# A change to a kernel

A Trainium2 kernel in raw Bass. Each change is traced through the code before it is run; then its result is given, and at the end why.

## The inputs

From the reference program:

~~~python
kernel_name = 'mk_perceiver_d1_seqx_r8_0be8db'
~~~

The reference program's inputs, by name, type and shape:

~~~text
x: float32 [1, 64, 512]
ctx_4096: float32 [1, 6272, 512]
L0_xattn_Wq: float32 [512, 4096]
L0_xattn_bq: float32 [4096]
L0_xattn_Wkv: float32 [512, 2048]
L0_xattn_bkv: float32 [2048]
L0_xattn_Wo: float32 [4096, 512]
L0_xattn_bo: float32 [512]
L0_attn_codes_attn: int32 [4, 512, 512]
L0_attn_scales_attn: float32 [4, 512, 8]
L0_attn_codes_gu: int32 [2, 1792, 512]
L0_attn_scales_gu: float32 [2, 1792, 8]
L0_attn_codes_down: int32 [512, 1792]
L0_attn_scales_down: float32 [512, 28]
L0_attn_lora_A_h: float32 [6, 16, 512]
L0_attn_lora_A_down: float32 [16, 1792]
L0_attn_lora_B_attn: float32 [4, 512, 16]
L0_attn_lora_B_gu: float32 [2, 1792, 16]
L0_attn_lora_B_down: float32 [512, 16]
L0_ffn_W_base: float32 [512, 512]
L0_ffn_b_base: float32 [512]
L0_ffn_enc0: float32 [32, 512]
L0_ffn_enc1: float32 [8, 512]
L0_ffn_coefs0: float32 [3, 512, 32]
L0_ffn_coefs1: float32 [3, 512, 8]
L0_ffn_mask0: bool [3, 512, 32]
L0_ffn_mask1: bool [3, 512, 8]
~~~

## The kernel

This version passes the check below. Parts that the changes do not touch are left out, as marked.

~~~python
from contextlib import ExitStack
import numpy as np
import concourse.bass as bass
from concourse import mybir
ALU = mybir.AluOpType
ACT = mybir.ActivationFunctionType
AX_X = mybir.AxisListType.X
F32 = mybir.dt.float32
F32R = mybir.dt.float32r
I32 = mybir.dt.int32
U16 = mybir.dt.uint16
U8 = mybir.dt.uint8
BF16 = mybir.dt.bfloat16
P = 128
HID = 512
KT = HID // P
TOK = 64
KEYS = 6272
D = 128
NKV = 8
G = 4
NH = NKV * G
ROWS = G * TOK
RT = ROWS // P
CT = 7
CHUNK = CT * P
NCH = KEYS // CHUNK
HALF = CHUNK // 2
SCALE = float(1.0 / np.sqrt(D))
FFN = 1792
FT = FFN // P
RANK = 16
R0, R1, NEXP = 32, 8, 3
RR = R0 + R1
QBLK = 64
NF4 = [-1.0, -0.6961928009986877, -0.5250730514526367, -0.39491748809814453, -0.28444138169288635,
       -0.18477343022823334, -0.09105003625154495, 0.0, 0.07958029955625534, 0.16093020141124725,
       0.24611230194568634, 0.33791524171829224, 0.44070982933044434, 0.5626170039176941,
       0.7229568362236023, 1.0]
TW = 512
def lines_above():
    return [(NF4[p + 1] - NF4[p], NF4[p] - (NF4[p + 1] - NF4[p]) * p) for p in (8, 10, 12, 14)]
def lines_below():
    slopes = [NF4[p] - NF4[p + 1] for p in (0, 2, 4)] + [(NF4[5] - NF4[7]) / 2.0]
    return [(a, -NF4[p] - a * p) for a, p in zip(slopes, (0, 2, 4, 6))]
LINES = lines_above() + lines_below()
ATT_TILES = 4 * KT
GU_COLS = 2 * FFN // TW
GU_TILES = KT * GU_COLS
NT = ATT_TILES + GU_TILES + FT
EXTRA = NT - NCH * NKV
PIECE = CHUNK // 4
PIECES = KT * (CHUNK // PIECE)
PAIR_PIECES = (5, 5, 5, 1)
EPS = 1e-5
HIGHEST = 3.0e38
def split_matmuls(nc, out, hi, lo, rhi, rlo, start=True, stop=True):
    nc.tensor.matmul(out, hi, rhi, start=start, stop=False)
    nc.tensor.matmul(out, hi, rlo, start=False, stop=False)
    return nc.tensor.matmul(out, lo, rhi, start=False, stop=stop)
def wait_apart(eng, sem, value, passed):
    eng.wait_ge(sem, value)
    eng.sem_inc(passed, 1)
def perceiver_block(nc, x, ctx_t, wq, bq, wkv, bk, bv, wo, bo, codes, scales, lora_a, lora_a_down, lora_b,
                    lora_b_down, w_base, b_base, enc, coefs, mask, fourier, ident_in, out):
    with ExitStack() as top:
        def sem(name):
            return top.enter_context(nc.semaphore(name))
        where = {}
        def sb(stack, name, shape, dt):
            handle = stack.enter_context(nc.sbuf_tensor(name, shape, dt))
            where[name] = nc.sbuf_base - 4 * int(np.prod(shape[1:]))
            return handle
        def psum(stack, name, shape):
            return stack.enter_context(nc.psum_tensor(name, shape, F32))
        weights = nc.dram_tensor("expanded_weights", [NT - EXTRA, P, TW], F32).ap()
        four_dram = nc.dram_tensor("folded_fourier", [RR, HID], F32).ap()
        ident = sb(top, "ident", [P, P], F32)
# ... lines 79 to 87 left out
        bk_sb = sb(phase1, "bk_sb", [P, NKV], F32)
        even_hi = sb(phase1, "ctx_even_hi", [P, KT, CHUNK], F32R)
        even_lo = sb(phase1, "ctx_even_lo", [P, KT, CHUNK], F32R)
        prologue(nc, ctx_t, x, wq, bq, wkv, bk, bv, coefs, mask, fourier, ident_in, ident, acc, denom, mins,
                 bv_sb, bk_sb, four_dram, wkv_hi, wkv_lo, q_hi, q_lo, even_hi, even_lo, sem, sb, psum)
        attention_and_tail(nc, ctx_t, codes, scales, weights, wo, bo, lora_a, lora_a_down, lora_b, lora_b_down, w_base,
                           b_base, enc, out, x, four_dram, ident, acc, denom, mins, bk_sb, bv_sb, wkv_hi, wkv_lo,
                           q_hi, q_lo, even_hi, even_lo, where, sem, sb, psum)
        phase1.close()
def prologue(nc, ctx_t, x, wq, bq, wkv, bk, bv, coefs, mask, fourier, ident_in, ident, acc, denom, mins, bv_sb,
             bk_sb, four_dram, wkv_hi, wkv_lo, q_hi, q_lo, ctx_hi, ctx_lo, sem, sb, psum):
    STAGES = 3
    WQ_SLOTS = 4
    NG = NH // 8
    CTX_LOADS = KT // 2
    with ExitStack() as st:
        x_sb = sb(st, "x_in_sb", [TOK, HID], F32)
        w_four = sb(st, "w_four_out", [RR, HID], F32)
        xhat = sb(st, "xhat0", [TOK, HID], F32)
        stats = sb(st, "stats0", [TOK, 6], F32)
        mv = sb(st, "mv0", [TOK, 4], F32)
        xt = sb(st, "xt0", [P, KT, TOK], F32)
        bq_sb = sb(st, "bq_sb", [P, NH], F32)
# ... lines 111 to 130 left out
        def staged(n):
            slot = n % STAGES
            if n < KT:
                return wkv[:, n], stage[:, slot], wkv_hi[:, n], wkv_lo[:, n]
            k = 2 * (n - KT)
            place = stage[:, slot, 0:2 * CHUNK].rearrange("p (k c) -> p k c", k=2)
            return ctx_t[0, k:k + 2].rearrange("k p c -> p k c"), place, ctx_hi[:, k:k + 2], ctx_lo[:, k:k + 2]
        LOADS = KT + CTX_LOADS
        block = st.enter_context(nc.Block())
        @block.sync
        def _(sp):
            sp.dma_start(x_sb[:], x).then_inc(x_in, 16)
            sp.dma_start(ident[:], ident_in).then_inc(x_in, 16)
            for g in range(NG * 2):
                if g == 2:
                    for dst, src in ((bq_sb, bq), (bk_sb, bk), (bv_sb, bv)):
                        sp.dma_start(dst[:], src).then_inc(vecs_in, 16)
                if g >= WQ_SLOTS:
                    sp.wait_ge(q_psum, g - WQ_SLOTS + 1)
                sp.dma_start(wq_sb[:, g % WQ_SLOTS], wq[:, :, g * TW:(g + 1) * TW]).then_inc(
                    wq_in[g % WQ_SLOTS], 16)
            sp.wait_ge(folded_out, 1)
            sp.dma_start(four_dram, w_four[:]).then_inc(four_stored, 16)
            sp.wait_ge(four_stored, 16)
        @block.scalar
        def _(act):
            def load(n):
                src, place, _, _ = staged(n)
                act.dma_start(place, src).then_inc(stage_in[n % STAGES], 16)
            load(0)
            act.wait_ge(var_ready, 1)
            nc.scalar.activation(mv[:, 3:4], mv[:, 2:3], ACT.Sqrt).then_inc(std_ready, 1)
            for n in range(1, STAGES):
                load(n)
            for n in range(LOADS):
                _, place, hi, _ = staged(n)
                act.wait_ge(stage_in[n % STAGES], 16 * (n // STAGES + 1))
                nc.scalar.activation(hi, place, ACT.Copy).then_inc(stage_rounded, 1)
                if n >= 1 and n - 1 + STAGES < LOADS:
                    act.wait_ge(stage_split, n)
                    load(n - 1 + STAGES)
        @block.gpsimd
        def _(pool):
            pool.dma_start(co[:], coefs).then_inc(coef_in, 16)
            pool.dma_start(mk[:], mask).then_inc(coef_in, 16)
            pool.dma_start(four[:], fourier).then_inc(four_in, 16)
            pool.wait_ge(coef_in, 32)
            nc.gpsimd.tensor_copy(cm[:], mk[:]).then_inc(masked, 1)
            pool.wait_ge(masked, 1)
            nc.gpsimd.tensor_tensor(cm[:], cm[:], co[:], ALU.mult).then_inc(masked, 1)
            pool.wait_ge(masked, 2)
            nc.gpsimd.tensor_tensor(ws[:], cm[:, :, 0, :], cm[:, :, 1, :], ALU.add).then_inc(masked, 1)
            pool.wait_ge(masked, 3)
            nc.gpsimd.tensor_tensor(ws[:], ws[:], cm[:, :, 2, :], ALU.add).then_inc(summed, 1)
            nc.gpsimd.memset(acc[:], 0.0)
            nc.gpsimd.memset(denom[:], 0.0)
            nc.gpsimd.memset(mins[:], HIGHEST)
        @block.vector
        def _(dve):
            dve.wait_ge(x_in, 32)
            nc.vector.bn_stats(stats[:], x_sb[:]).then_inc(ln_step, 1)
            dve.wait_ge(ln_step, 1)
            nc.vector.bn_aggr(mv[:, 0:2], stats[:]).then_inc(ln_step, 1)
            dve.wait_ge(ln_step, 2)
            nc.vector.tensor_scalar(mv[:, 2:3], mv[:, 1:2], EPS, None, ALU.add).then_inc(var_ready, 1)
            dve.wait_ge(std_ready, 1)
            nc.vector.reciprocal(mv[:, 2:3], mv[:, 3:4]).then_inc(ln_step, 1)
            dve.wait_ge(ln_step, 3)
            nc.vector.tensor_scalar(xhat[:], x_sb[:], mv[:, 0:1], mv[:, 2:3], ALU.subtract,
                                    ALU.mult).then_inc(xhat_ready, 1)
            dve.wait_ge(xt_psum, 1)
            nc.vector.tensor_copy(xt[:], p_x[:]).then_inc(xt_ready, 1)
            dve.wait_ge(vecs_in, 48)
            def split_stage(n):
                _, place, hi, lo = staged(n)
                dve.wait_ge(stage_rounded, n + 1)
                nc.vector.tensor_tensor(lo, place, hi.bitcast(F32), ALU.subtract).then_inc(stage_split, 1)
            def finish_queries(g):
                dve.wait_ge(q_psum, 2 * g + 2)
                heads = q_f[:, g % 2].rearrange("p (h t) -> p h t", h=8)
                nc.vector.tensor_tensor(heads, p_q[:, g % 2].rearrange("p (h t) -> p h t", h=8),
                                        bq_sb[:, 8 * g:8 * g + 8].unsqueeze(2).broadcast_to([P, 8, TOK]),
                                        ALU.add).then_inc(q_biased, 1)
                dve.wait_ge(q_biased, g + 1)
                two = slice(2 * g, 2 * g + 2)
                q3 = q_f[:, g % 2].rearrange("p (h r) -> p h r", h=2)
                nc.vector.tensor_copy(q_hi[:, two], q3).then_inc(q_rounded, 1)
                dve.wait_ge(q_rounded, g + 1)
                nc.vector.tensor_tensor(q_lo[:, two], q3, q_hi[:, two].bitcast(F32), ALU.subtract)
            for n in range(LOADS):
                split_stage(n)
                if n % 2 == 1:
                    finish_queries(n // 2)
                if n == 0:
                    dve.wait_ge(folded, 1)
                    nc.vector.tensor_scalar(w_four[:], p_w[:], 0.5, None, ALU.mult).then_inc(folded_out, 1)
            finish_queries(NG - 1)
        @block.tensor
        def _(pe):
            pe.wait_ge(xhat_ready, 1)
            for k in range(KT):
                t = nc.tensor.transpose(p_x[:, k, :], xhat[:, k * P:(k + 1) * P], ident[0:TOK, 0:TOK])
            t.then_inc(xt_psum, 1)
            pe.wait_ge(xt_ready, 1)
            pe.wait_ge(summed, 1)
            pe.wait_ge(four_in, 16)
            for k in range(KT):
                m = nc.tensor.matmul(p_w[:], ws[:, k, :], four[:, k, :], start=(k == 0), stop=(k == KT - 1))
            m.then_inc(folded, 1)
            for g in range(2 * NG):
                pe.wait_ge(wq_in[g % WQ_SLOTS], 16 * (g // WQ_SLOTS + 1))
                if g >= 4 and g % 2 == 0:
                    pe.wait_ge(q_biased, g // 2 - 1)
                for h in range(4):
                    col = (g % 2) * 4 * TOK + h * TOK
                    for k in range(KT):
                        m = nc.tensor.matmul(p_q[:, (g // 2) % 2, col:col + TOK],
                                             wq_sb[:, g % WQ_SLOTS, k, h * D:(h + 1) * D], xt[:, k, :],
                                             start=(k == 0), stop=(k == KT - 1))
                m.then_inc(q_psum, 1)
def attention_and_tail(nc, ctx_t, codes, scales, weights, wo, bo, lora_a, lora_a_down, lora_b, lora_b_down, w_base,
                       b_base, enc, out, x, four_dram, ident, acc, denom, mins, bk_sb, bv_sb, wkv_hi, wkv_lo,
                       q_hi, q_lo, even_hi, even_lo, where, sem, sb, psum):
    with ExitStack() as st:
        ctx_st = sb(st, "ctx_st", [P, PIECE], F32)
        ctx_hi = [even_hi, sb(st, "ctx_odd_hi", [P, KT, CHUNK], F32R)]
        ctx_lo = [even_lo, sb(st, "ctx_odd_lo", [P, KT, CHUNK], F32R)]
        v_hi = sb(st, "v_hi", [P, CT, 2 * D], F32R)
        v_lo = sb(st, "v_lo", [P, CT, 2 * D], F32R)
        k_hi = sb(st, "k_hi", [P, CHUNK], F32R)
        k_lo = sb(st, "k_lo", [P, CHUNK], F32R)
        probs = sb(st, "probs", [P, RT, CHUNK], F32)
        pt_hi = sb(st, "pt_hi", [P, CT, ROWS], F32R)
        pt_lo = sb(st, "pt_lo", [P, CT, ROWS], F32R)
        o_t = sb(st, "o_t", [P, ROWS], F32)
        small = sb(st, "drop_and_offsets", [P, RT + 4], F32)
        drop, offsets = small[:, 0:RT], small[:, RT:RT + 4]
        alpha = sb(st, "alpha", [P, 4, RT], F32)
        rowsum = sb(st, "rowsum", [P, 4, RT], F32)
        scale = sb(st, "scale", [P, TW], F32)
        code = sb(st, "code", [P, TW], I32)
        code16 = sb(st, "code16", [P, TW], BF16)
        slots = sb(st, "slots", [P, 7, TW], F32)
        p_kv = psum(st, "p_kv", [P, 2, 512])
        p_s = psum(st, "p_s", [P, 2, 512])
        p_t = psum(st, "p_t", [P, 2, 512])
        p_o = psum(st, "p_o", [P, 512])
        p_ot = psum(st, "p_ot", [P, 512])
        ctx_in, ctx_rounded, ctx_split = sem("ctx_in"), sem("ctx_rounded"), sem("ctx_split")
        kv_psum, kv_rounded, kv_split = sem("kv_psum"), sem("kv_rounded"), sem("kv_split")
        scores_psum, scores_out = sem("scores_psum"), sem("scores_out")
        stat_step, max_ready = sem("stat_step"), sem("max_ready")
        alpha_ready, exp_ready, denom_scaled = sem("alpha_ready"), sem("exp_ready"), sem("denom_scaled")
        pt_psum, pt_rounded, pt_split = sem("pt_psum"), sem("pt_rounded"), sem("pt_split")
        o_psum, o_out, ot_psum, ot_added = sem("o_psum"), sem("o_out"), sem("ot_psum"), sem("ot_added")
        code_in, scale_in = sem("code_in"), sem("scale_in")
        code_narrow, offsets_ready = sem("code_narrow"), sem("offsets_ready")
        act_lines, pool_lines, merged, joined = sem("act_lines"), sem("pool_lines"), sem("merged"), sem("joined")
        scaled, weight_out = sem("scaled"), sem("weight_out")
        pool_passed = sem("pool_passed")
        NB = NCH * NKV
        KV_USES = CT + 4
        ACT_LINES = ((1, 1), (2, 2), (4, 4), (5, 5))
        def v_use(s, h, t):
            return 2 + KV_USES * (4 * s + h // 2) + t
        def k_use(s, h, c):
            return 2 + KV_USES * (4 * s + h // 2) + CT + 2 * (h % 2) + c
        def v_bank(h, t):
            return (h // 2 + t) % 2
        def k_bank(h, c):
            return (h // 2 + 1 + c) % 2
        RING_ODD = 6
        WB = RING_ODD + 4 * (NKV // 2)
        WO_SLOTS = NH // 2
        SLOTS = (NH + NT - EXTRA) // 2
        ITEMS = SLOTS + KT // 2
        GU_FIRST = ATT_TILES
        GU_PAIRS = GU_COLS // 2
        GU_STEPS = GU_PAIRS + 1
        LAST = GU_COLS - 1
        UPPER = slice(TOK, 2 * TOK)
        LOWER = slice(0, TOK)
        SUMMED = range(WO_SLOTS, WO_SLOTS + 3 * KT // 2)
        LAST_I = NB - 1
        def over(name, shape, place, skip=0):
            return nc.alloc_sbuf_tensor_at(name, shape, F32, offset=where[place] + skip)
        ring_odd = over("ring_odd", [P, RING_ODD, 2, TW], "ctx_odd_hi")
        extra = over("extra_tiles", [P, EXTRA, TW], "ctx_odd_hi", RING_ODD * 2 * TW * 4)
        ring_hi = over("ring_hi", [P, KT, 2 * NKV * D], "wkv_hi")
        ring_lo = over("ring_lo", [P, KT, 2 * NKV * D], "wkv_lo")
        def place_in_turn(place, tensors):
            got, skip = [], 0
            for name, shape in tensors:
                got.append(over(name, shape, place, skip))
                skip += -(-4 * int(np.prod(shape[1:])) // 32) * 32
            return got
        row = [TOK, HID]
        turned_rows = [P, KT, TOK]
        ot, qkv_sum, x_sb, bo_sb, x_bo, la, lb_qkv, lb_o, e_qkv = place_in_turn("ctx_even_hi", (
            ("ot", [P, NKV, ROWS]), ("qkv_sum", [P, KT, TW]), ("x_sb", row), ("bo_sb", row), ("x_bo", row),
            ("la", [P, KT, 6 * RANK]), ("lb_qkv", [3 * RANK, HID]), ("lb_o", [RANK, HID]),
            ("e_qkv", [3 * RANK, TOK])))
        lb_gu, lad, en, e_f = place_in_turn("q_hi", (
            ("lb_gu", [RANK, 2, FFN]), ("lad", [P, FT, RANK]), ("en", [P, KT, RR]), ("e_f", [RR, TOK])))
        xa, z, av, zt = place_in_turn("k_hi", (("xa", row), ("z", row), ("av", row), ("zt", turned_rows)))
        y, y_xa, xb, z2, sums, res, at, yt = place_in_turn("v_hi", (
            ("y", row), ("y_xa", row), ("xb", row), ("z2", row), ("sums", row), ("res", row),
            ("at", turned_rows), ("yt", turned_rows)))
        gate, ht = place_in_turn("pt_hi", (("gate", [P, 2, 5, 2 * P]), ("ht", [P, FT, TOK])))
        bb_sb, lb_d, w_four, z2t = place_in_turn("probs", (
            ("bb_sb", row), ("lb_d", [RANK, HID]), ("w_four", [RR, HID]), ("z2t", turned_rows)))
        e_small, = place_in_turn("o_t", (("e_small", [RANK, 4, TOK]),))
        stats, mv, spare = place_in_turn("ctx_st", (
            ("stats", [TOK, 2, 6]), ("mv", [TOK, 2, 4]), ("spare", [P, 8])))
        pb = [p_kv[:, 0], p_kv[:, 1], p_s[:, 0], p_s[:, 1], p_t[:, 0], p_t[:, 1], p_o[:], p_ot[:]]
        WO_BANK, TURN_BANK, RANK_BANK, QKV_BANK, DOWN_BANK = 2, 3, 4, 5, 7
        GU_BANKS = (5, 6)
        w_in = [sem(f"w_in{i}") for i in range(WB)]
        w_used, small_in, late_in = sem("w_used"), sem("small_in"), sem("late_in")
        rows_in, gated_in = sem("rows_in"), sem("gated_in")
        denom_summed, inverted, divided = sem("denom_summed"), sem("inverted"), sem("divided")
        attn_turned, attn_t = sem("attn_turned"), sem("attn_t")
        rows = [(bo_sb[:], bo.partition_broadcast(TOK)), (x_sb[:], x)]
        smalls = [(la[:], lora_a), (lb_qkv[:], lora_b[0:3 * RANK, 0:HID]),
                  (lb_o[:], lora_b[3 * RANK:4 * RANK, 0:HID])]
        gateds = [(lb_gu[:, 0, :], lora_b[4 * RANK:5 * RANK, :]), (lb_gu[:, 1, :], lora_b[5 * RANK:6 * RANK, :]),
                  (lad[:], lora_a_down), (en[:], enc)]
        late = [(lb_d[:], lora_b_down), (bb_sb[:], b_base.partition_broadcast(TOK)), (w_four[:], four_dram)]
        names = {}
        def tile_quarters(n):
            m = n % WB
            if m < RING_ODD:
                return ring_odd[:, m].rearrange("p t (b c) -> p (t b) c", b=2)
            pair, which = divmod(m - RING_ODD, 4)
            slab = ring_hi if which % 2 == 0 else ring_lo
            first = (which // 2 * NKV + 2 * pair) * D
            return slab[:, :, first:first + 2 * D]
        def tile_of(n, j):
            return tile_quarters(n)[:, 2 * j:2 * j + 2]
        def as_quarters(bank):
            return bank.rearrange("p (b c) -> p b c", b=2)
        def tile_number(n, j):
            tile = 2 * n - NH
            pair, k = divmod((tile - GU_FIRST) // 2, KT)
            if tile >= GU_FIRST and pair < GU_PAIRS:
                return GU_FIRST + 2 * KT * pair + KT * j + k
            return tile + j
        def tile_source(n, j):
            if n < WO_SLOTS:
                return wo[2 * n + j]
            if n >= SLOTS:
                return w_base[:, 2 * (n - SLOTS) + j]
            return weights[tile_number(n, j)]
        def step(name):
            if name not in names:
                names[name] = sem(name)
            return names[name]
        block = st.enter_context(nc.Block())
        @block.sync
        def _(sp):
            def load_ctx(s, piece, first=False):
                if not first:
                    sp.wait_ge(ctx_split, PIECES * (s - 1) + piece)
                k, q = piece // 4, piece % 4
                sp.dma_start(ctx_st[:], ctx_t[s, k, :, q * PIECE:(q + 1) * PIECE]).then_inc(ctx_in, 16)
            def codes_of(n, first=False):
                if not first:
                    sp.wait_ge(code_narrow, n)
                sp.dma_start(code[:], codes[n]).then_inc(code_in, 16)
            def scales_of(n, first=False):
                if not first:
                    sp.wait_ge(scaled, n)
                for b in range(2):
                    sp.dma_start(scale[b * QBLK:(b + 1) * QBLK, :],
                                 scales[n, b].partition_broadcast(QBLK)).then_inc(scale_in, 16)
            def load_slot(n):
                if n >= WB:
                    old = n - WB
                    if old in SUMMED:
                        sp.wait_ge(step("qkv_summed"), max(1, old - SUMMED[0] - KT + 1))
                    else:
                        sp.wait_ge(w_used, old + 1 if old < SUMMED[0] else old + 1 - len(SUMMED))
                if WO_SLOTS <= n < SLOTS:
                    sp.wait_ge(weight_out, 16 * (tile_number(n, 1) + 1))
                for j in range(2):
                    sp.dma_start(tile_of(n, j), as_quarters(tile_source(n, j))).then_inc(w_in[n % WB], 16)
            def tile_out(n):
                sp.wait_ge(scaled, n + 1)
                sp.dma_start(weights[n], slots[:, 3, :]).then_inc(weight_out, 16)
# ... lines 420 to 422 left out
            def chunk(s, last):
                piece = 0
                for pair in range(NKV // 2):
                    n = NKV * s + 2 * pair
                    start = n == 0
                    def load(q):
                        if not last and q < PAIR_PIECES[pair]:
                            load_ctx(s + 1, piece + q, start and q == 0)
                    end = last and pair == NKV // 2 - 1
                    load(0)
# ... lines 433 to 437 left out
                    load(3)
                    if not end:
                        codes_of(n + 3)
                    load(4)
                    if last and pair == 0:
                        sp.wait_ge(kv_psum, k_use(s - 1, NKV - 2, 1) + 1)
                        for slot in range(RING_ODD):
                            load_slot(slot)
                    if last:
                        sp.wait_ge(kv_psum, k_use(s, 2 * pair, 1) + 1)
                        for slot in range(RING_ODD + 4 * pair, RING_ODD + 4 * pair + 4):
                            load_slot(slot)
# ... lines 450 to 458 left out
                            load_slot(slot)
                    tile_out(n + 1)
                    scales_of(n + 2)
                    piece += PAIR_PIECES[pair]
            chunk(0, False)
            for s in range(1, NCH - 1):
                chunk(s, False)
            chunk(NCH - 1, True)
            sp.wait_ge(pt_psum, 4 * NB)
            for slot in range(WB + 4, SLOTS):
                if slot == WB + 6:
                    codes_of(NB + 1)
                    scales_of(NB + 1)
                load_slot(slot)
            for dst, src in late:
                sp.dma_start(dst, src).then_inc(late_in, 16)
            for slot in range(SLOTS, ITEMS):
                load_slot(slot)
            sp.wait_ge(step("final"), 1)
            sp.dma_start(out, res[:]).then_inc(step("stored"), 16)
            sp.wait_ge(step("stored"), 16)
        @block.gpsimd
        def _(pool):
            def split_ctx(s, piece, half):
                n, k = PIECES * (s - 1) + piece, piece // 4
                keys = slice(piece % 4 * PIECE, (piece % 4 + 1) * PIECE)
                wait_apart(pool, ctx_rounded, n + 1, pool_passed)
                nc.gpsimd.tensor_tensor(ctx_lo[half][:, k, keys], ctx_st[:], ctx_hi[half][:, k, keys].bitcast(F32),
                                        ALU.subtract).then_inc(ctx_split, 1)
            def narrow(n, first=False):
                wait_apart(pool, code_in, 16 * (n + 1), pool_passed)
                if not first:
                    wait_apart(pool, act_lines, 4 * n, pool_passed)
                    wait_apart(pool, pool_lines, 4 * n, pool_passed)
                nc.gpsimd.tensor_copy(code16[:], code[:]).then_inc(code_narrow, 1)
            def line(j, slot):
                nc.gpsimd.tensor_scalar(slots[:, slot, :], code16[:], LINES[j][0], LINES[j][1], ALU.mult,
                                        ALU.add).then_inc(pool_lines, 1)
            def first_lines(n, first=False):
                wait_apart(pool, code_narrow, n + 1, pool_passed)
                if not first:
                    wait_apart(pool, scaled, n, pool_passed)
                line(0, 0)
                line(6, 6)
                if not first:
                    wait_apart(pool, weight_out, 16 * min(n, NB), pool_passed)
                line(3, 3)
            def last_line(n):
                wait_apart(pool, merged, 6 * n + 1, pool_passed)
                line(7, 1)
            def join(n):
                wait_apart(pool, merged, 6 * n + 6, pool_passed)
                nc.gpsimd.tensor_tensor(slots[:, 0, :], slots[:, 0, :], slots[:, 4, :], ALU.subtract).then_inc(joined, 1)
                wait_apart(pool, scale_in, 32 * (n + 1), pool_passed)
                wait_apart(pool, joined, n + 1, pool_passed)
                place = slots[:, 3, :] if n < NB else extra[:, n - NB, :]
                nc.gpsimd.tensor_tensor(place, slots[:, 0, :], scale[:], ALU.mult).then_inc(scaled, 1)
            def add_rowsum(i, h):
                wait_apart(pool, alpha_ready, i + 1, pool_passed)
                nc.gpsimd.tensor_tensor(denom[:, h, :], denom[:, h, :], alpha[:, h % 4, :], ALU.mult).then_inc(
                    denom_scaled, 1)
                wait_apart(pool, denom_scaled, i + 1, pool_passed)
                wait_apart(pool, exp_ready, 2 * i + 2, pool_passed)
                nc.gpsimd.tensor_tensor(denom[:, h, :], denom[:, h, :], rowsum[:, h % 4, :], ALU.add).then_inc(
                    denom_summed, 1)
            for k, (j, _) in enumerate(ACT_LINES):
                m = nc.gpsimd.memset(offsets[:, k:k + 1], LINES[j][1])
            m.then_inc(offsets_ready, 1)
            narrow(0, True)
            first_lines(0, True)
            def chunk(s, par, last):
                piece = 0
                for pair in range(NKV // 2):
                    n = NKV * s + 2 * pair
                    def split(q):
                        if not last and q < PAIR_PIECES[pair]:
                            split_ctx(s + 1, piece + q, 1 - par)
                    end = last and pair == NKV // 2 - 1
                    last_line(n)
# ... lines 538 to 548 left out
                    if end:
                        wait_apart(pool, rows_in, 16 * len(rows), pool_passed)
                        nc.gpsimd.tensor_tensor(x_bo[:], x_sb[:], bo_sb[:], ALU.add).then_inc(step("x_bo"), 1)
                    join(n + 1)
                    first_lines(n + 2)
                    split(4)
                    piece += PAIR_PIECES[pair]
            chunk(0, 0, False)
            for s2 in range(0, NCH // 2 - 1):
# ... lines 558 to 568 left out
        def _(pe):
            def project_keys(bank, half, h, c, k):
                cols = slice(h * D, (h + 1) * D)
                keys = slice(c * HALF, (c + 1) * HALF)
                m = split_matmuls(nc, p_kv[:, bank, 0:HALF], wkv_hi[:, k, cols], wkv_lo[:, k, cols],
                                  ctx_hi[half][:, k, keys], ctx_lo[half][:, k, keys],
                                  start=(k == 0), stop=(k == KT - 1))
                if k == KT - 1:
                    m.then_inc(kv_psum, 1)
            def static_first(i):
                return isinstance(i, int) and i == 0
            def turn_output(i):
                pe.wait_ge(o_out, i + 1)
                if not static_first(i):
                    pe.wait_ge(ot_added, i)
                for r in range(RT):
                    m = nc.tensor.transpose(p_ot[:, r * D:(r + 1) * D], o_t[:, r * P:(r + 1) * P], ident[:])
                m.then_inc(ot_psum, 1)
            def turn_probs(i, c, skip):
                if c == 0:
                    pe.wait_ge(exp_ready, 2 * i + 2)
                if not skip:
                    pe.wait_ge(pt_split, 4 * i + c - 1)
                for t in range(2 * c, min(2 * c + 2, CT)):
                    for r in range(RT):
                        col = (t % 2) * ROWS + r * P
                        m = nc.tensor.transpose(p_t[:, c % 2, col:col + P], probs[:, r, t * P:(t + 1) * P], ident[:])
                m.then_inc(pt_psum, 1)
            def scores(i, h, kuse, static):
                for c in range(2):
                    pe.wait_ge(kv_split, kuse + c + 1)
                    for r in range(RT):
                        bank = p_s[:, r, 0:HALF] if c == 0 else p_kv[:, k_bank((h - 1) % NKV, r), 0:HALF]
                        if c == 0 and not static:
                            pe.wait_ge(scores_out, 4 * i - 3 + r)
                        m = split_matmuls(nc, bank, q_hi[:, h, r * P:(r + 1) * P],
                                          q_lo[:, h, r * P:(r + 1) * P], k_hi[:, c * HALF:(c + 1) * HALF],
                                          k_lo[:, c * HALF:(c + 1) * HALF])
                        m.then_inc(scores_psum, 1)
            def values(s, h, half):
                for t in range(CT):
                    if t < 2:
                        pe.wait_ge(scores_out, 4 * (NKV * s + h) + 4)
                    pe.wait_ge(kv_split, v_use(s, h, t) - 1)
                    cols = slice((NKV + h) * D, (NKV + h + 2) * D)
                    for k in range(KT):
                        keys = slice(t * P, (t + 1) * P)
                        m = split_matmuls(nc, p_kv[:, v_bank(h, t), 0:2 * D], ctx_hi[half][:, k, keys],
                                          ctx_lo[half][:, k, keys], wkv_hi[:, k, cols], wkv_lo[:, k, cols],
                                          start=(k == 0), stop=(k == KT - 1))
                    m.then_inc(kv_psum, 1)
            def prev_values(s, h):
                i = NKV * s + h - 1
# ... lines 622 to 633 left out
            HALVES = (LOWER, UPPER)
            def stream(bank, lhs, first, last=False, upper_done=False):
                n = used[0]
                used[0] += 1
                pe.wait_ge(w_in[n % WB], 32 * (n // WB + 1))
                for j in range(2):
                    m = nc.tensor.matmul(as_quarters(bank[HALVES[j], :]), lhs[j], tile_of(n, j), start=first,
                                         stop=(last or (upper_done and j == 1)))
                m.then_inc(w_used, 1)
            def turn(name, src, dst):
                for k in range(KT):
                    m = nc.tensor.transpose(dst[:, k * TOK:(k + 1) * TOK], src[:, k * P:(k + 1) * P],
                                            ident[0:TOK, 0:TOK])
                m.then_inc(step(f"{name}_turned"), 1)
            def into_rank(dst, lhs, rhs, name):
                for k in range(len(lhs)):
                    m = nc.tensor.matmul(dst, lhs[k], rhs[k], start=(k == 0), stop=(k == len(lhs) - 1))
                m.then_inc(step(name), 1)
            wo_psum, qkv_psum, down_psum = pb[WO_BANK], pb[QKV_BANK], pb[DOWN_BANK]
            def turn_attention(h):
                pe.wait_ge(divided, h + 1)
                if h >= 2:
                    pe.wait_ge(attn_t, h - 1)
                for r in range(RT):
                    m = nc.tensor.transpose(pb[h % 2][:, r * P:(r + 1) * P], acc[:, h, r, :], ident[:])
                m.then_inc(attn_turned, 1)
            def project_out(h):
                pe.wait_ge(attn_t, h + 1)
                for g in range(0, G, 2):
                    stream(wo_psum, [ot[:, h, (g + j) * TOK:(g + j + 1) * TOK] for j in range(2)], h + g == 0,
                           h == NKV - 1 and g == G - 2)
            def block_work(s, h, half, first, last):
                i = NKV * s + h
                first = first and h == 0
# ... lines 668 to 688 left out
                if nh == 0:
                    pe.wait_ge(ctx_split, PIECES * (s + 1))
                pe.wait_ge(kv_split, k_use(s, h, 0) - 1)
                pe.wait_ge(scores_out, 4 * i + 4)
                for k in range(KT):
                    project_keys(k_bank(h, 0), nhalf, nh, 0, k)
                turn_probs(i, 0, first)
                if not first:
                    turn_output(i - 1)
                pe.wait_ge(kv_split, k_use(s, h, 1) - 1)
                project_keys(k_bank(h, 1), nhalf, nh, 1, 0)
                turn_probs(i, 1, first)
# ... lines 701 to 757 left out
            def turn_gated(c):
                pe.wait_ge(step("h_ready"), c + 1)
                if c >= 2:
                    pe.wait_ge(step("h_t"), c - 1)
                for j in range(2 if c < GU_PAIRS else 1):
                    m = nc.tensor.transpose(pb[c % 2][:, j * P:(j + 1) * P], gate[:, c % 2, 4, j * P:(j + 1) * P],
                                            ident[:])
                m.then_inc(step("h_turned"), 1)
# ... lines 766 to 800 left out
            def low_down(first, last):
                for t in range(first, last):
                    m = nc.tensor.matmul(pb[RANK_BANK][0:RANK, 0:TOK], lad[:, t], ht[:, t], start=(t == 0),
                                         stop=(t == FT - 1))
                return m
# ... lines 806 to 833 left out
                stream(wo_psum, [z2t[:, 2 * n + j] for j in range(2)], n == 0, upper_done=(n == KT // 2 - 1))
            pe.wait_ge(step("e_f"), 1)
            nc.tensor.matmul(wo_psum[LOWER, :], e_f[:], w_four[:], start=False, stop=True).then_inc(step("f_psum"), 1)
        @block.scalar
        def _(act):
            def round_kv(use, dst, src, bias=None):
                act.wait_ge(kv_psum, use + 1)
                nc.scalar.activation(dst, src, ACT.Identity, bias=0.0 if bias is None else bias).then_inc(kv_rounded, 1)
            def round_keys(use, bank, nh, c):
                round_kv(use, k_hi[:, c * HALF:(c + 1) * HALF], p_kv[:, bank, 0:HALF], bk_sb[:, nh:nh + 1])
            def round_values(s, h, t):
                round_kv(v_use(s, h, t), v_hi[:, t], p_kv[:, v_bank(h, t), 0:2 * D])
            def round_probs(i, c):
                act.wait_ge(pt_psum, 4 * i + c + 1)
                n = min(2, CT - 2 * c)
                nc.scalar.activation(pt_hi[:, 2 * c:2 * c + n, :].rearrange("p t q -> p (t q)"),
                                     p_t[:, c % 2, 0:n * ROWS], ACT.Copy).then_inc(pt_rounded, 1)
            def output_out(i):
                act.wait_ge(o_psum, i + 1)
                nc.scalar.activation(o_t[:], p_o[:, 0:ROWS], ACT.Copy).then_inc(o_out, 1)
            def round_ctx(s, h, par, q, last):
                if last or q >= PAIR_PIECES[h // 2]:
                    return
                piece = sum(PAIR_PIECES[:h // 2]) + q
                act.wait_ge(ctx_in, 16 * (PIECES * s + piece + 1))
                keys = slice(piece % 4 * PIECE, (piece % 4 + 1) * PIECE)
                nc.scalar.activation(ctx_hi[1 - par][:, piece // 4, keys], ctx_st[:], ACT.Copy).then_inc(ctx_rounded, 1)
            def lines(n, first=False):
                act.wait_ge(code_narrow, n + 1)
                if not first:
                    act.wait_ge(joined, n)
                for k, (j, slot) in enumerate(ACT_LINES):
                    nc.scalar.activation(slots[:, slot, :], code16[:], ACT.Identity, bias=offsets[:, k:k + 1],
                                         scale=LINES[j][0]).then_inc(act_lines, 1)
            def load_table(function, place):
                nc.scalar.activation(spare[:, place:place + 1], ident[:, 0:1], function)
            def root(n):
                act.wait_ge(step(f"variance{n}"), 1)
                nc.scalar.activation(mv[:, n, 3:4], mv[:, n, 2:3], ACT.Sqrt).then_inc(step(f"deviation{n}"), 1)
            def divide(h):
                act.wait_ge(inverted, h + 1)
                act.wait_ge(ot_added, (NCH - 1) * NKV + h + 1)
                for r in range(RT):
                    m = nc.scalar.activation(acc[:, h, r, :], acc[:, h, r, :], ACT.Copy, scale=denom[:, h, r:r + 1])
                m.then_inc(divided, 1)
            def block_work(s, h, half, first, last):
                i = NKV * s + h
                par = h % 4
                now = 0 if half else 3
                act.wait_ge(max_ready, i + 1)
                nc.scalar.activation(alpha[:, par, :], drop, ACT.Exp).then_inc(alpha_ready, 1)
                for r in range(RT):
                    nc.scalar.activation(probs[:, r, :], probs[:, r, :], ACT.Exp, bias=mins[:, h, r, now:now + 1],
                                         scale=-1.0, accum_out=rowsum[:, par, r:r + 1]).then_inc(exp_ready, 1)
                    if r == 0 and h % 2 == 0:
                        round_values(s, h, 0)
                if not (first and h == 0):
                    output_out(i - 1)
                if h % 2 == 0:
                    for t in range(1, CT):
                        round_values(s, h, t)
                        if t == 1:
                            round_ctx(s, h, half, 0, last)
                else:
                    round_ctx(s, h, half, 3, last)
                if last and h == NKV - 1:
                    divide(h - 2)
# ... lines 901 to 904 left out
                nh = (h + 1) % NKV
                round_keys(k_use(s, h, 0), k_bank(h, 0), nh, 0)
                for c in range(2):
                    round_probs(i, c)
                if h % 2 == 0:
                    round_ctx(s, h, half, 1, last)
                round_keys(k_use(s, h, 1), k_bank(h, 1), nh, 1)
                for c in range(2, 4):
                    round_probs(i, c)
                round_ctx(s, h, half, 2 if h % 2 == 0 else 4, last)
                if last and h >= 2:
                    divide(h - 2)
                lines(i + 1)
            act.wait_ge(offsets_ready, 1)
            for c in range(2):
                round_keys(c, k_bank(NKV - 1, c), 0, c)
# ... lines 921 to 939 left out
            for c in range(GU_STEPS):
                w = 2 * P if c < GU_PAIRS else P
                act.wait_ge(step("gu_psum"), c + 1)
                if c >= 2:
                    act.wait_ge(step("one_plus"), c - 1)
                nc.scalar.activation(gate[:, c % 2, 0, 0:w], pb[GU_BANKS[c % 2]][:, 0:w], ACT.Exp,
                                     scale=-1.0).then_inc(step("exp_gate"), 1)
# ... lines 947 to 949 left out
        def _(dve):
            def split_kv(use, dst, src, hi, bias=None):
                dve.wait_ge(kv_rounded, use + 1)
                if bias is None:
                    nc.vector.tensor_tensor(dst, src, hi.bitcast(F32), ALU.subtract).then_inc(kv_split, 1)
                else:
                    nc.vector.scalar_tensor_tensor(dst, src, bias, hi.bitcast(F32), ALU.add,
                                                   ALU.subtract).then_inc(kv_split, 1)
            def split_keys(use, bank, nh, c):
                keys = slice(c * HALF, (c + 1) * HALF)
                split_kv(use, k_lo[:, keys], p_kv[:, bank, 0:HALF], k_hi[:, keys], bk_sb[:, nh:nh + 1])
            def split_probs(i, c):
                dve.wait_ge(pt_rounded, 4 * i + c + 1)
                n = min(2, CT - 2 * c)
                nc.vector.tensor_tensor(pt_lo[:, 2 * c:2 * c + n, :].rearrange("p t q -> p (t q)"),
                                        p_t[:, c % 2, 0:n * ROWS],
                                        pt_hi[:, 2 * c:2 * c + n, :].rearrange("p t q -> p (t q)").bitcast(F32),
                                        ALU.subtract).then_inc(pt_split, 1)
            def add_output(i, h):
                dve.wait_ge(alpha_ready, i + 1)
                dve.wait_ge(ot_psum, i + 1)
                par = h % 4
                for r in range(RT):
                    m = nc.vector.scalar_tensor_tensor(acc[:, h, r, :], acc[:, h, r, :], alpha[:, par, r:r + 1],
                                                       p_ot[:, r * D:(r + 1) * D], ALU.mult, ALU.add)
                m.then_inc(ot_added, 1)
            def score_stats(i, h, half):
                now = 0 if half else 3
                for c in range(2):
# ... lines 979 to 987 left out
                dve.wait_ge(stat_step, i + 1)
                nc.vector.tensor_tensor(drop, mins[:, h, :, now], mins[:, h, :, 3 - now], ALU.subtract).then_inc(
                    max_ready, 1)
            def larger(slot, other):
                nc.vector.tensor_tensor(slots[:, slot, :], slots[:, slot, :], slots[:, other, :], ALU.max).then_inc(merged, 1)
            def larger_or_zero(slot, other):
                nc.vector.scalar_tensor_tensor(slots[:, slot, :], slots[:, slot, :], 0.0, slots[:, other, :], ALU.max,
                                               ALU.max).then_inc(merged, 1)
# ... lines 996 to 1015 left out
            def invert(h):
                dve.wait_ge(denom_summed, (NCH - 1) * NKV + h + 1)
                nc.vector.reciprocal(denom[:, h, :], denom[:, h, :]).then_inc(inverted, 1)
            def attention_t(h):
                dve.wait_ge(attn_turned, h + 1)
                nc.vector.tensor_scalar(ot[:, h, :], pb[h % 2][:, 0:ROWS], bv_sb[:, h:h + 1], None,
                                        ALU.add).then_inc(attn_t, 1)
            pairs = KT // 2
            def sum_quarters(n):
                return qkv_sum[:, 2 * n:2 * n + 2].rearrange("p t (b c) -> p (t b) c", b=2)
            def sum_q_k(n):
                q, k = WO_SLOTS + n, WO_SLOTS + pairs + n
                for p in (q, k):
                    dve.wait_ge(w_in[p % WB], 32 * (p // WB + 1))
                nc.vector.tensor_tensor(sum_quarters(n), tile_quarters(q), tile_quarters(k),
                                        ALU.add).then_inc(step("q_k_summed"), 1)
            def sum_v(n):
                p = WO_SLOTS + 2 * pairs + n
                dst = sum_quarters(n)
                dve.wait_ge(step("q_k_summed"), n + 1)
                dve.wait_ge(w_in[p % WB], 32 * (p // WB + 1))
                nc.vector.tensor_tensor(dst, dst, tile_quarters(p), ALU.add).then_inc(step("qkv_summed"), 1)
            def add_halves(dst, bank, other, name):
                nc.vector.tensor_tensor(dst[:], bank[UPPER, :], other[:], ALU.add).then_inc(step(name), 1)
                dve.wait_ge(step(name), 1)
            def norm(n, rows, dst, meanwhile=None):
                dve.wait_ge(step(f"rows{n}"), 1)
                nc.vector.bn_stats(stats[:, n], rows).then_inc(step(f"moments{n}"), 1)
                dve.wait_ge(step(f"moments{n}"), 1)
                nc.vector.bn_aggr(mv[:, n, 0:2], stats[:, n]).then_inc(step(f"mean{n}"), 1)
                dve.wait_ge(step(f"mean{n}"), 1)
                nc.vector.tensor_scalar(mv[:, n, 2:3], mv[:, n, 1:2], EPS, None, ALU.add).then_inc(step(f"variance{n}"), 1)
                if meanwhile:
                    meanwhile()
                dve.wait_ge(step(f"deviation{n}"), 1)
                nc.vector.reciprocal(mv[:, n, 2:3], mv[:, n, 3:4]).then_inc(step(f"inverse{n}"), 1)
                dve.wait_ge(step(f"inverse{n}"), 1)
                nc.vector.tensor_scalar(dst, rows, mv[:, n, 0:1], mv[:, n, 2:3], ALU.subtract,
                                        ALU.mult).then_inc(step(f"normed{n}"), 1)
            def turned(name, dst, bank):
                dve.wait_ge(step(f"{name}_turned"), 1)
                nc.vector.tensor_copy(dst[:], bank[:, 0:KT * TOK].rearrange("p (k t) -> p k t", k=KT)).then_inc(
                    step(f"{name}_t"), 1)
            def block_work(s, h, half, first, last):
                i = NKV * s + h
                score_stats(i, h, half)
# ... lines 1062 to 1156 left out
            def gated_t(c):
                dve.wait_ge(step("h_turned"), c + 1)
                bank = pb[c % 2]
                if c < GU_PAIRS:
                    for j in range(2):
                        m = nc.vector.tensor_copy(
                            ht[:, 4 * c:4 * c + 4, :].rearrange("p (i j) t -> p j i t", j=2)[:, j],
                            bank[:, j * P:(j + 1) * P].rearrange("p (i t) -> p i t", i=2))
                else:
                    m = nc.vector.tensor_copy(ht[:, 4 * c:4 * c + 2, :],
                                              bank[:, 0:P].rearrange("p (i t) -> p i t", i=2))
                m.then_inc(step("h_t"), 1)
# ... lines 1169 to 1208 left out
def fourier_matrix(n):
    t = np.arange(n)
    rows = np.zeros((n, n))
    rows[0] = 1.0 / np.sqrt(n)
    for f in range(1, (n - 1) // 2 + 1):
        rows[2 * f - 1] = np.sqrt(2.0 / n) * np.cos(2 * np.pi * f * t / n)
        rows[2 * f] = np.sqrt(2.0 / n) * np.sin(2 * np.pi * f * t / n)
    rows[n - 1] = (1.0 - 2.0 * (t % 2)) / np.sqrt(n)
    return rows.astype(np.float32)
def kernel(**inputs):
# ... lines 1219 to 1223 left out
    def k_tiles(m):
        return m.reshape(-1, P, m.shape[1]).transpose(1, 0, 2)
    def weight_tiles(m):
        o, i = m.shape
        return m.T.reshape(i // P, P, o // TW, TW).transpose(0, 2, 1, 3).reshape(-1, P, TW)
    def scale_tiles(m):
        o, b = m.shape
        return m.T.reshape(b // 2, 2, o // TW, TW).transpose(0, 2, 1, 3).reshape(-1, 2, TW)
    def all_tiles(f, att, gate_up, down):
        both = gate_up.reshape(2, GU_COLS, TW // 2, -1).transpose(1, 0, 2, 3).reshape(GU_COLS, TW, -1)
        return _np.concatenate([f(m) for m in att] + [f(m) for m in both] + [f(down)])
# ... lines 1235 to 1268 left out
    for name, m in laid.items():
        m = _np.ascontiguousarray(m)
        arrays[f"in_{name}"] = m
        args.append(nc.dram_tensor(f"in_{name}", m.shape, _mybir.dt.from_np(m.dtype), kind="ExternalInput").ap())
    args.append(nc.dram_tensor("out_x", (TOK, HID), _mybir.dt.float32, kind="ExternalOutput").ap())
# ... lines 1274 to 1277 left out
~~~

## The check

Each version is built for the chip and then run in the instruction-level simulator with its race detector on. The run must end, and the outputs must be finite and agree with the reference within bounds. A version can fail by a data race, a semaphore race, a deadlock, NaN or inf, wrong values, a read of memory that it has not written, or a refusal by the build. The simulator fills memory that was never written with NaN and refuses most reads of bytes that still belong to an earlier tile. The race detector takes semaphore waits and drains, with what follows from them, as order. Queue order serves between TensorE's matmuls and transposes, except in the row-tile case below; on another engine it does not order a compute instruction's write after an earlier compute instruction's read, whatever the distance. It also counts as data races, when nothing orders them, two engines on one PSUM bank and 32-partition quadrant, reads included; two matmuls from different row tiles of one tiling mode into one bank and quadrant; and two Pool instructions in which different Q7 cores both read or both write the same 16 partitions, the cores being counted from each operand's start partition. A wait on an engine's compute instruction covers its earlier compute instructions. Most reads of SBUF or PSUM bytes last written under another tensor's name are refused, padding included.

## Change 1, to the kernel above

~~~diff
--- before.py
+++ after.py
@@ -49,9 +49,8 @@
 GU_TILES = KT * GU_COLS
 NT = ATT_TILES + GU_TILES + FT
 EXTRA = NT - NCH * NKV
-PIECE = CHUNK // 4
-PIECES = KT * (CHUNK // PIECE)
-PAIR_PIECES = (5, 5, 5, 1)
+PIECES = KT
+PAIR_PIECES = (2, 1, 1, 0)
 EPS = 1e-5
 HIGHEST = 3.0e38
 def split_matmuls(nc, out, hi, lo, rhi, rlo, start=True, stop=True):
@@ -252,7 +251,7 @@
                        b_base, enc, out, x, four_dram, ident, acc, denom, mins, bk_sb, bv_sb, wkv_hi, wkv_lo,
                        q_hi, q_lo, even_hi, even_lo, where, sem, sb, psum):
     with ExitStack() as st:
-        ctx_st = sb(st, "ctx_st", [P, PIECE], F32)
+        sb(st, "small_rows", [P, 224], F32)
         ctx_hi = [even_hi, sb(st, "ctx_odd_hi", [P, KT, CHUNK], F32R)]
         ctx_lo = [even_lo, sb(st, "ctx_odd_lo", [P, KT, CHUNK], F32R)]
         v_hi = sb(st, "v_hi", [P, CT, 2 * D], F32R)
@@ -314,6 +313,7 @@
         LAST_I = NB - 1
         def over(name, shape, place, skip=0):
             return nc.alloc_sbuf_tensor_at(name, shape, F32, offset=where[place] + skip)
+        ctx_raw = [over("ctx_even_raw", [P, KT, CHUNK], "ctx_even_lo"), over("ctx_odd_raw", [P, KT, CHUNK], "ctx_odd_lo")]
         ring_odd = over("ring_odd", [P, RING_ODD, 2, TW], "ctx_odd_hi")
         extra = over("extra_tiles", [P, EXTRA, TW], "ctx_odd_hi", RING_ODD * 2 * TW * 4)
         ring_hi = over("ring_hi", [P, KT, 2 * NKV * D], "wkv_hi")
@@ -340,7 +340,7 @@
         bb_sb, lb_d, w_four, z2t = place_in_turn("probs", (
             ("bb_sb", row), ("lb_d", [RANK, HID]), ("w_four", [RR, HID]), ("z2t", turned_rows)))
         e_small, = place_in_turn("o_t", (("e_small", [RANK, 4, TOK]),))
-        stats, mv, spare = place_in_turn("ctx_st", (
+        stats, mv, spare = place_in_turn("small_rows", (
             ("stats", [TOK, 2, 6]), ("mv", [TOK, 2, 4]), ("spare", [P, 8])))
         pb = [p_kv[:, 0], p_kv[:, 1], p_s[:, 0], p_s[:, 1], p_t[:, 0], p_t[:, 1], p_o[:], p_ot[:]]
         WO_BANK, TURN_BANK, RANK_BANK, QKV_BANK, DOWN_BANK = 2, 3, 4, 5, 7
@@ -389,10 +389,9 @@
         @block.sync
         def _(sp):
             def load_ctx(s, piece, first=False):
-                if not first:
-                    sp.wait_ge(ctx_split, PIECES * (s - 1) + piece)
-                k, q = piece // 4, piece % 4
-                sp.dma_start(ctx_st[:], ctx_t[s, k, :, q * PIECE:(q + 1) * PIECE]).then_inc(ctx_in, 16)
+                if s >= 2:
+                    sp.wait_ge(kv_psum, k_use(s - 2, NKV - 2, 1) + 1)
+                sp.dma_start(ctx_raw[s % 2][:, piece], ctx_t[s, piece]).then_inc(ctx_in, 16)
             def codes_of(n, first=False):
                 if not first:
                     sp.wait_ge(code_narrow, n)
@@ -480,11 +479,9 @@
         @block.gpsimd
         def _(pool):
             def split_ctx(s, piece, half):
-                n, k = PIECES * (s - 1) + piece, piece // 4
-                keys = slice(piece % 4 * PIECE, (piece % 4 + 1) * PIECE)
-                wait_apart(pool, ctx_rounded, n + 1, pool_passed)
-                nc.gpsimd.tensor_tensor(ctx_lo[half][:, k, keys], ctx_st[:], ctx_hi[half][:, k, keys].bitcast(F32),
-                                        ALU.subtract).then_inc(ctx_split, 1)
+                wait_apart(pool, ctx_rounded, PIECES * (s - 1) + piece + 1, pool_passed)
+                nc.gpsimd.tensor_tensor(ctx_lo[half][:, piece], ctx_raw[half][:, piece],
+                                        ctx_hi[half][:, piece].bitcast(F32), ALU.subtract).then_inc(ctx_split, 1)
             def narrow(n, first=False):
                 wait_apart(pool, code_in, 16 * (n + 1), pool_passed)
                 if not first:
@@ -856,8 +853,8 @@
                     return
                 piece = sum(PAIR_PIECES[:h // 2]) + q
                 act.wait_ge(ctx_in, 16 * (PIECES * s + piece + 1))
-                keys = slice(piece % 4 * PIECE, (piece % 4 + 1) * PIECE)
-                nc.scalar.activation(ctx_hi[1 - par][:, piece // 4, keys], ctx_st[:], ACT.Copy).then_inc(ctx_rounded, 1)
+                nc.scalar.activation(ctx_hi[1 - par][:, piece], ctx_raw[1 - par][:, piece], ACT.Copy).then_inc(
+                    ctx_rounded, 1)
             def lines(n, first=False):
                 act.wait_ge(code_narrow, n + 1)
                 if not first:
~~~

### Trace

1. The hunks, in order.
 - Constants: `PIECES` goes from 16 to 4 and `PAIR_PIECES` from (5,5,5,1) to (2,1,1,0). `PIECE` is gone.
 - Allocation: `ctx_st` becomes an unnamed-in-Python buffer `small_rows`, [P, 224].
 - New views: `ctx_raw` lies over `ctx_even_lo` and `ctx_odd_lo`.
 - `stats`, `mv` and `spare` move to `small_rows`.
 - `load_ctx`: the wait on `ctx_split` is removed, a wait on `kv_psum` is added for s >= 2, and the destination is `ctx_raw[s % 2][:, piece]`.
 - `split_ctx`: Pool subtracts in place, from raw into `ctx_lo`.
 - `round_ctx`: ScalarE reads raw and writes `ctx_hi`.

2. Space and addresses. The old staging took 224*4 = 896 bytes per partition, and `small_rows` takes the same. `where["ctx_even_lo"]` and `where["ctx_odd_lo"]` are filled by `sb`, which both allocations use. Each raw view is 4*896*4 = 14336 bytes, the size of its host. `stats` 48 (rounded to 64), `mv` 32 and `spare` 32 fit in 896. The new views consume no new space.

3. Piece counts. In chunk s, pair 0 handles pieces 0 and 1, pair 1 piece 2, pair 2 piece 3, pair 3 none. In `round_ctx`, `sum(PAIR_PIECES[:h // 2]) + q` gives 0, 1, 2, 3. It calls q = 0 and q = 1 on even h, so each piece is rounded once. The wait target for chunk 0 is 16, 32, 48, 64, and for chunk 5, 336 to 384. PE waits `ctx_split` >= 4*(s+1), which is four splits per chunk. The totals agree.

4. Names and written bytes. DMA writes `ctx_odd_raw`; ScalarE and Pool read it under that name; Pool then writes `ctx_lo[half]`, and PE reads `ctx_lo`. For the even half the prologue wrote `ctx_even_lo`, PE reads that in chunk 0, then the DMA for s = 2 rewrites it as raw and Pool rewrites it as lo. No read crosses a name. The half indices match: loading chunk s+1 uses (s+1) % 2, and ScalarE and Pool use 1 - par.

5. In-place Pool subtract: can it destroy data still wanted? Input and output cover the same 896 elements in the same order, so each element is read before its own write. ScalarE's read of raw is ended by `ctx_rounded`, on which Pool waits at PIECES*(s-1)+piece+1. For s = 1, piece 0 this is 1, and for s = 6, piece 3 it is 24, the last increment. All operands are in SBUF, start at partition 0 and are 4-byte; that is legal for Pool, and each core keeps its own 16 partitions.

6. Does the load overwrite lo while PE reads it? `load_ctx(2, 0)` runs in chunk 1 and waits `kv_psum` >= k_use(0, 6, 1)+1 = 2+33+7+0+1+1 = 44. Use 43 is the second half of head 7's keys, produced in block 6. Block 7 projects head 0 of the next chunk from the other half. Values of heads 6 and 7 are uses 35 to 41, earlier in the same PE stream. Matmuls complete in program order, so 44 covers every reader. For s = 6 the wait names chunk 4, same arithmetic. Pool's earlier write of those bytes is before PE through `ctx_split`. The new wait closes the reuse hazard, and `ctx_hi` as well, since ScalarE writes it only after the load.

7. For s = 1 no wait stands. `ctx_odd_lo` was free memory after the prologue's block, whose visible DMAs are waited on inside it. Nothing in chunk 0 reads the odd half before `ctx_split` reaches 4.

8. Tail overlays. `ring_odd` is 6*2*512*4 = 24576 bytes and `extra` 2*512*4 = 4096, together 28672, exactly odd hi plus odd lo. SP waits k_use(5, 6, 1)+1 before the ring loads. Raw writes of chunk 5 reach PE through the split chain, so they are ordered.

9. What went with the removed wait? Formerly `sp.wait_ge(ctx_split, PIECES * (s - 1) + piece)` let at most one context DMA be in flight, which made `ctx_in` >= 16*(n+1) unambiguous. Now `load_ctx(1, 0)` and `load_ctx(1, 1)` have no wait of their own. Both add 16 to `ctx_in`, a few increments at a time from up to 16 DMA engines. ScalarE waits `ctx_in` >= 16 for piece 0. Increments from piece 1's DMA can fill that count while some of piece 0's share is still outstanding. The Trainium skill's DMA page says exactly this of two DMAs in flight on one semaphore, and that completion is not FIFO per issuing engine.

10. Can some other SP wait separate the two? The part between `load(0)` and `load(3)` is left out. A `codes_of` or `tile_out` standing between them could order them only if Pool had already done `split(0)`. The Pool order there is left out too. No printed line gives that order.

11. Do later pairs overlap? Before the next pair's `load(0)`, SP runs `tile_out(n + 1)`, waiting `scaled` from Pool's `join(n + 1)`. If `split(1)` comes earlier in Pool's hidden lines, that proves piece 1 landed; pieces 2 and 3 are then alone. Only the two pieces of pair 0 are exposed, in every chunk from 0 to 5; in chunks 1 to 5 both `kv_psum` waits have the same target, so the second blocks nothing.

12. Other multi-DMA semaphores, as contrast: `w_in` is waited at 32*(n//WB+1), `scale_in` at 32*(n+1), `coef_in` at 32. Each waits for the whole group. `ctx_in` would be waited at the first DMA's share of a group of two.

13. Weighing. Names, sizes, reuse and counts close. The open fault is `ctx_in` >= 16 with two loads able to be in flight, a wait that different increments can meet. The data race on raw piece 0 is its consequence. The forecast is a semaphore race at pair 0 of chunk 0, with doubt because hidden waits might separate the two loads.

Verdict before the run: it fails with a semaphore race (chance of passing: 42 in 100).

### Result

The version failed with a semaphore race.

~~~text
SemaphoreRace: SP (I-386) increments semaphore 127:ctx_in from 16 to 32 and is not ordered after Activation (I-11023)'s wait for it >= 16, which can be met by SP (I-383) (incremented it to 16) and also by this update: on hardware the wait may pass after either.
~~~

## Trying a fix

Step 9 found this fault. SP I-383 and I-386 are the piece 0 and piece 1 loads; Activation I-11023 is piece 0's wait for 16, which increments from I-386 can also meet. Two semaphores, alternating by piece, separate the pair without serialising it.

~~~diff
--- before.py
+++ after.py
@@ -276,5 +276,6 @@
         p_o = psum(st, "p_o", [P, 512])
         p_ot = psum(st, "p_ot", [P, 512])
-        ctx_in, ctx_rounded, ctx_split = sem("ctx_in"), sem("ctx_rounded"), sem("ctx_split")
+        ctx_in = [sem("ctx_in0"), sem("ctx_in1")]
+        ctx_rounded, ctx_split = sem("ctx_rounded"), sem("ctx_split")
         kv_psum, kv_rounded, kv_split = sem("kv_psum"), sem("kv_rounded"), sem("kv_split")
         scores_psum, scores_out = sem("scores_psum"), sem("scores_out")
@@ -392,5 +393,5 @@
                 if s >= 2:
                     sp.wait_ge(kv_psum, k_use(s - 2, NKV - 2, 1) + 1)
-                sp.dma_start(ctx_raw[s % 2][:, piece], ctx_t[s, piece]).then_inc(ctx_in, 16)
+                sp.dma_start(ctx_raw[s % 2][:, piece], ctx_t[s, piece]).then_inc(ctx_in[piece % 2], 16)
             def codes_of(n, first=False):
                 if not first:
@@ -853,5 +854,5 @@
                     return
                 piece = sum(PAIR_PIECES[:h // 2]) + q
-                act.wait_ge(ctx_in, 16 * (PIECES * s + piece + 1))
+                act.wait_ge(ctx_in[piece % 2], 16 * (PIECES // 2 * s + piece // 2 + 1))
                 nc.scalar.activation(ctx_hi[1 - par][:, piece], ctx_raw[1 - par][:, piece], ACT.Copy).then_inc(
                     ctx_rounded, 1)
~~~

Pieces 0 and 2 count on one semaphore, 1 and 3 on the other; chunk s waits for 32*s+16, then 32*s+32. Piece 2 follows `tile_out(n + 1)`, whose `scaled` wait likely covers Pool's first two splits, and so ScalarE's waits. One more semaphore is needed. The remaining doubt is the hidden order of the splits and a reuse fault that the first message hid; both look unlikely. Chance of passing: 84 in 100.

The patched version passed the check.

The run confirms that two alternating semaphores remove the race and that no second fault stood behind it; the patched version was not run on a chip. The patch cures the fault: both loads of pair 0 may still be in flight, so nothing of the change is given up beyond one more semaphore. That piece 2's load follows the wait for piece 0 was guessed from left-out lines, as the forecast's "likely" says.

## Why change 1 failed

The deciding rule is the Trainium skill's DMA page: two DMAs in flight on one semaphore can meet a wait before the first has fully landed, because the count mixes the engines of both.

Before the change, load n waited for n splits, so each load was split before the next was issued.

By that page a chip is harmed too: ScalarE could round partly stale `ctx_raw` data (not run).

The trace in hindsight. Step 9 decided it, through the removed `ctx_split` wait and the target of 16.

Step 7 is false where it says "Nothing in chunk 0 reads the odd half before `ctx_split` reaches 4": `round_ctx` and `split_ctx` read odd raw in chunk 0, and those splits are what bring it to 4. PE's reads alone wait for 4.

Steps 10 and 11 rested on left-out lines. The result settles step 10's doubt for pieces 0 and 1 of the first load: no hidden wait separates them. That chunks 1 to 5 are exposed as well, the message does not show. That piece 2 is not exposed to piece 0's wait, nor piece 3 to piece 1's, agrees with the pass of the patched version, where each such pair still shares a semaphore. Printed lines bear it out: `codes_of(n + 3)` stands before the next pair's `load(0)` and waits for `narrow(n + 2)`, which waits for `act_lines` >= 4*(n + 2), and ScalarE's `lines(n + 1)` comes after the `round_ctx` calls of block n. So the "only if" of step 10 is too strict: a `codes_of` can order a load after ScalarE's wait through `act_lines`, with no split by Pool. The reuse reasoning of step 6 and the overlays of steps 4 and 8 are carried unchanged by the patched version. In step 6, "Pool's earlier write of those bytes" holds only from s = 3 on: for s = 2 the prologue's VectorE wrote `ctx_even_lo`, in `split_stage`.

To carry over. When a change drops the wait that kept one DMA at a time on a shared semaphore, check each intermediate wait value: if a second DMA on that semaphore can be issued before the first is waited for, the count no longer says which one landed.
